# A change to a kernel

A Trainium2 kernel in raw Bass. Each change is traced through the code before it is run; then its result is given, and at the end why.

## The inputs

From the reference program:

~~~python
kernel_name = 'mk_decoder_postln_d1_seqx_r8_07e46f'
~~~

The reference program's inputs, by name, type and shape:

~~~text
x: float32 [4, 256, 256]
ctx_1024: float32 [4, 256, 128]
L0_attn_w_qkv: float32 [6144, 256]
L0_attn_w_o: float32 [256, 2048]
L0_xattn_Wq: float32 [128, 128]
L0_xattn_bq: float32 [128]
L0_xattn_Wk: float32 [128, 128]
L0_xattn_bk: float32 [128]
L0_ffn_weight: float32 [256, 256]
L0_ffn_gate_w: float32 [8, 256]
L0_ffn_A_w: float32 [8, 16, 256]
L0_ffn_B_w: float32 [8, 256, 16]
~~~

## The kernel

This version passes the check below. Parts that the changes do not touch are left out, as marked.

~~~python
from contextlib import ExitStack
import concourse.bass as bass
from concourse import mybir
F32 = mybir.dt.float32
F32R = mybir.dt.float32r
ALU = mybir.AluOpType
ACT = mybir.ActivationFunctionType
AX = mybir.AxisListType
P = 128
BATCH, SEQ, DM = 4, 256, 256
HEADS, HD, WINDOW = 16, 128, 64
CTX = 128
EXPERTS, RANK = 8, 16
# ... lines 14 to 16 left out
TOK = BATCH * SEQ
KT = DM // P
TILES = TOK // P
GROUPS = HEADS // 2
HALF = HEADS
UNITS = 2 * HALF
PAIR = 2 * SEQ
S0 = SEQ // 2
SW = 2 * S0
TW = SW + WINDOW
LOGITS = EXPERTS + EXPERTS * RANK
# ... lines 28 to 34 stand in the diff
        def sb(name, shape, dt=F32):
            return ctx.enter_context(nc.sbuf_tensor(name, shape, dt))
        def bank(name):
            return ctx.enter_context(nc.psum_tensor(name, [P, 512], F32))
        def sem(name):
            return ctx.enter_context(nc.semaphore(name))
        x_hi = sb("x_hi", [P, KT, TOK], F32R)
        x_lo = sb("x_lo", [P, KT, TOK], F32R)
        acc = sb("acc", [P, TILES, DM])
# ... lines 44 to 50 left out
        o_hi = sb("o_hi", [P, HEADS * DM], F32R)
        o_lo = sb("o_lo", [P, HEADS * DM], F32R)
# ... lines 53 to 59 left out
        head_hi = sb("head_hi", [P, 4, PAIR], F32R)
        head_lo = sb("head_lo", [P, 4, PAIR], F32R)
        energy = sb("energy", [P, BATCH, 2, SEQ])
        mix_T = sb("mix_T", [P, BATCH, 2, SEQ])
# ... lines 64 to 69 left out
        ident = ident_pad[:, P:2 * P]
        cross_w = sb("cross_w", [P, 2 * CTX + 2])
        xq_w, xk_w, xbias = cross_w[:, 0:CTX], cross_w[:, CTX:2 * CTX], cross_w[:, 2 * CTX:]
        ffn_w = sb("ffn_w", [P, KT, FW])
        lora_b = sb("lora_b", [P, DM])
# ... lines 75 to 86 left out
        moments = sb("moments", [P, 3, TILES, 2])
        spread = sb("spread", [P, 3, TILES])
        carried = sb("carried", [P, 2, TILES])
        rstd = sb("rstd", [P, 3, TILES])
        nshift = sb("nshift", [P, TILES])
# ... lines 92 to 94 left out
        ebias = sb("ebias", [P, TILES])
        lexp = sb("lexp", [P, TILES, EXPERTS])
        before = sb("before", [P, TILES, EXPERTS, 2, EXPERTS])
        rank = sb("rank", [P, TILES * EXPERTS])
        chosen = sb("chosen", [P, TILES, EXPERTS])
        gsum = sb("gsum", [P, TILES])
        ginv = sb("ginv", [P, TILES])
# ... lines 102 to 115 stand in the diff
        def lora_t(part):
            i, n = part
            return lora[:, 0, i // 2 % 2, i % 2 * P:(i % 2 + n) * P].rearrange("p (m n) -> p m n", n=P)
        def lora_tT(part):
# ... lines 120 to 134 stand in the diff
        piece_in = [sem(f"piece_in{i}") for i in range(4)]
        hi_done = [sem(f"hi_done{i}") for i in range(4)]
        lo_done = [sem(f"lo_done{i}") for i in range(4)]
        xhi_done, xlo_done, x2hi_done, x2lo_done = (
            sem(n) for n in ("xhi_done", "xlo_done", "x2hi_done", "x2lo_done"))
        zeroed, warmed = sem("zeroed"), sem("warmed")
        xproj_ready, xproj_copied = sem("xproj_ready"), sem("xproj_copied")
        energy_ready, energy_copied, xmax_done, xexp_done, xinv_done, energy_done = (
            sem(n) for n in ("energy_ready", "energy_copied", "xmax_done", "xexp_done", "xinv_done", "energy_done"))
        mix_ready, mix_copied = sem("mix_ready"), sem("mix_copied")
        q_ready, k_ready, v_ready, v_copied = (sem(n) for n in ("q_ready", "k_ready", "v_ready", "v_copied"))
        q_scaled, k_scaled, q_rotated, k_rotated = (
            sem(n) for n in ("q_scaled", "k_scaled", "q_rotated", "k_rotated"))
        scores_ready, masked_done, exp_done, rinv_done, probs_done = (
            sem(n) for n in ("scores_ready", "masked_done", "exp_done", "rinv_done", "probs_done"))
        t_ready, t_copied, o_ready = sem("t_ready"), sem("t_copied"), sem("o_ready")
        head_hi_done, head_done = sem("head_hi_done"), sem("head_done")
        y_ready, x1_summed = sem("y_ready"), sem("x1_summed")
        ln_moments = [sem(f"ln_moments{i}") for i in range(3)]
# ... lines 154 to 162 stand in the diff
                             "lora_done"))
        lT_ready, lT_copied, f_ready, x3_summed, x3_done, x3_done_act = (
            sem(n) for n in ("lT_ready", "lT_copied", "f_ready", "x3_summed", "x3_done", "x3_done_act"))
        out_done = sem("out_done")
# ... lines 167 to 169 left out
        def half(u):
            return u // HALF
        def group(u):
            return u // 2 % GROUPS
# ... lines 174 to 183 left out
        def o_part(which, g):
            return which[:, g * 2 * DM:(g + 1) * 2 * DM]
        block = ctx.enter_context(nc.Block())
        @block.sync
        def _(sp):
# ... lines 189 to 213 left out
            sp.dma_start(x_second, x_T[:, :, PAIR:2 * PAIR]).then_inc(xT2_in, 16)
            for p in range(1, UNITS - 4):
# ... lines 216 to 218 left out
                if p % 2 == 0 and p // 2 < GROUPS:
                    load_o(p // 2)
                if p == 6:
                    sp.dma_start(ffn_w[:, :, :], ffn_T).then_inc(ffn_in, 16)
                    sp.dma_start(lora_b[:, :], lora_bT).then_inc(ffn_in, 16)
                    sp.dma_start(tri[:, :], below).then_inc(ffn_in, 16)
# ... lines 225 to 231 stand in the diff
                sp.dma_start(out[:, part[0]:end(part), :], rows(part)).then_inc(out_done, 16)
            sp.wait_ge(out_done, 16 * 6)
        @block.tensor
        def _(pe):
            def three_passes(dst, w, x, first, last, **more):
                for n, (a, b) in enumerate(((0, 0), (0, 1), (1, 0))):
                    mm = pe.matmul(dst, w[a], x[b], start=first and n == 0, stop=last and n == 2, **more)
                return mm
            def tokens(u):
                return slice(half(u) * PAIR, (half(u) + 1) * PAIR)
            def project(dst, what, u):
                for k in range(KT):
                    mm = three_passes(dst[:, :], (qk_hi[:, u % 2, what, k, :], qk_lo[:, u % 2, what, k, :]),
# ... lines 245 to 250 left out
            def first_projections():
# ... lines 252 to 259 left out
                for what, (dst, ready) in enumerate(((bank_q, q_ready), (bank_k, k_ready))):
                    for k in range(KT):
                        mm = pe.matmul(dst[:, :], qk_lo[:, 0, what, k, :], x_hi[:, k, tokens(0)],
# ... lines 263 to 285 left out
            def scores(u):
# ... lines 287 to 290 left out
                for b in range(2):
                    o = b * SEQ
                    pe.matmul(bank_s[:, o:o + S0], q[:, o:o + P], k[:, o:o + P], start=True, stop=True,
                              skip_group_check=True)
                for b in range(2):
# ... lines 296 to 300 left out
                    mm = pe.matmul(bank_s[WINDOW:P, o + S0:o + SW], q[:, fourth:o + SEQ], k[:, third:o + SEQ],
                                   start=True, stop=True, skip_group_check=True)
                mm.then_inc(scores_ready, 1)
            def transposes(u):
                pe.wait_ge(probs_done, u + 1)
                wait(pe, t_copied, u)
                for b in range(2):
                    p, o = probs[:, u % 2, b, :], b * SEQ
                    pe.transpose(bank_t[:, o:o + P], p[:, S0:SW], ident)
                    mm = pe.transpose(bank_t[:, o + P:o + SEQ], p[:, 0:S0], ident)
                mm.then_inc(t_ready, 1)
            def attend(u):
                pair, j = u // 2 % 2, u % 2
                wait(pe, head_done, u)
                pe.wait_ge(v_copied, 2 * (u // 2) + 2)
                pe.wait_ge(t_copied, u + 1)
                for b in range(2):
                    o = b * SEQ
                    v = vals[:, pair, b, :, j * HD:(j + 1) * HD]
                    pe.matmul(bank_o[:, o:o + P + WINDOW], v[:, 0, :], probs_T[:, b, P:TW],
                              start=True, stop=False, skip_group_check=True)
                    mm = pe.matmul(bank_o[:, o + P:o + SEQ], v[:, 1, :], probs_T[:, b, 0:P],
# ... lines 323 to 345 stand in the diff
                w, o = (xq_w, xk_w)[n % 2], (n // 2) * PAIR
                pe.matmul(proj_bank[n][:, :], w[:, :], ctx_sb[:, o:o + PAIR],
                          start=True, stop=True).then_inc(xproj_ready, 1)
            def cross_energy(b):
                pe.wait_ge(xproj_copied, 4)
                for m in range(2):
                    o = b * SEQ
                    mm = pe.matmul(bank_o[:, m * SEQ:(m + 1) * SEQ], xq_sb[:, o + m * P:o + (m + 1) * P],
                                   xk_sb[:, o:o + SEQ], start=True, stop=True)
                mm.then_inc(energy_ready, 1)
            def cross_transposes(b):
                pe.wait_ge(energy_done, b + 1)
                for k in range(2):
                    for m in range(2):
# ... lines 360 to 387 stand in the diff
                if part == B0:
# ... lines 389 to 471 stand in the diff
            for n in range(4):
                cross_project(n)
# ... lines 474 to 496 left out
            transposes(UNITS - 2)
            out_project(UNITS - 5)
# ... lines 499 to 545 stand in the diff
                dve.wait_ge(ready, u + 1)
                wait(dve, rotated, u)
                h = HD // 2
                def both(rows):
                    return rows.rearrange("p (b n) -> p b n", b=2)
                def table(rows):
                    return rows.unsqueeze(1).to_broadcast([rows.shape[0], 2, SEQ])
# ... lines 553 to 555 left out
            def q_scale(u):
                rotate(u, q_ready, q_rotated, bank_q, 0).then_inc(q_scaled, 1)
# ... lines 558 to 580 left out
            def cross_normalise(b):
# ... lines 582 to 584 left out
                for m in range(2):
                    own = ident_pad[:, (1 - m) * P:(3 - m) * P]
                    last = dve.scalar_tensor_tensor(energy[:, b, m, :], energy[:, b, m, :], xinv[:, b, m:m + 1],
# ... lines 588 to 597 left out
            def moments_of(norm, part, summed):
                nonlocal counted
                i, n = part
                for m in range(n):
                    dve.bn_stats(stats[:, i + m, :], summed[:, m * DM:(m + 1) * DM]).then_inc(ln_stats, 1)
                counted += n
                dve.wait_ge(ln_stats, counted)
# ... lines 605 to 636 stand in the diff
                nonlocal steps
                steps += 1
                instruction.then_inc(gate_step, 1)
                return steps
            def gate_ranks(part):
                (i, n), e8, z = part, EXPERTS, end(part)
                logit = gates_sb[:, i:z, 0:e8]
                dve.wait_ge(ff_copied, z)
                largest = counted_gate(dve.tensor_reduce(nlmax[:, i:z], logit, AX.X, ALU.max, negate=True))
                dve.wait_ge(ln_rstd[1], z)
                dve.wait_ge(gate_step, largest)
                dve.tensor_tensor(ebias[:, i:z], nlmax[:, i:z], rstd[:, 1, i:z], ALU.mult).then_inc(lmax_done, n)
                for t in range(i, z):
                    other = logit[:, t - i, :].unsqueeze(1).to_broadcast([P, e8, e8])
                    mine = logit[:, t - i, :].unsqueeze(2).to_broadcast([P, e8, e8])
                    larger, equal = before[:, t, :, 0, :], before[:, t, :, 1, :]
                    compared = counted_gate(dve.tensor_tensor(equal, other, mine, ALU.is_equal))
                    dve.tensor_tensor(larger, other, mine, ALU.is_gt)
                for t in range(i, z):
                    equal = before[:, t, :, 1, :]
                    if t == i:
                        dve.wait_ge(gate_step, compared)
                    made = counted_gate(dve.tensor_tensor(
                        equal, equal, tri[:, :].rearrange("p (e f) -> p e f", f=e8), ALU.mult))
                dve.wait_ge(gate_step, made)
                return counted_gate(dve.tensor_reduce(
                    rank[:, i * e8:z * e8], before[:, i:z, :, :, :].rearrange("p m e t f -> p (m e) (t f)"),
                    AX.X, ALU.add))
            def gate_weights(part, ranked):
                (i, n), e8, z = part, EXPERTS, end(part)
                dve.wait_ge(lexp_done, z)
                dve.wait_ge(gate_step, ranked)
                for t in range(i, z):
                    made = counted_gate(dve.scalar_tensor_tensor(
                        chosen[:, t, :], rank[:, t * e8:(t + 1) * e8], 1.5, lexp[:, t, :], ALU.is_lt, ALU.mult,
                        accum_out=gsum[:, t:t + 1]))
                dve.wait_ge(gate_step, made)
                made = counted_gate(dve.reciprocal(ginv[:, i:z], gsum[:, i:z]))
                dve.wait_ge(gate_step, made)
                for t in range(i, z):
                    dve.scalar_tensor_tensor(lora_t(part)[:, t - i, :].rearrange("p (e r) -> p e r", e=e8),
                                             gates_sb[:, t, e8:LOGITS].rearrange("p (e r) -> p e r", e=e8),
                                             ginv[:, t:t + 1],
                                             chosen[:, t, :].unsqueeze(2).to_broadcast([P, e8, RANK]),
                                             ALU.mult, ALU.mult).then_inc(lora_done, 1)
            ranked_b0 = ranked_b1 = 0
            def between(p):
                nonlocal ranked_b0, ranked_b1
                if p in (4, 6, 8, 10):
                    cross_max((p - 4) // 2)
# ... lines 687 to 712 stand in the diff
            dve.memset(power[:, :], -0.5).then_inc(zeroed, 1)
            dve.memset(probs_T[P - WINDOW:P, :, 0:WINDOW], 0.0).then_inc(zeroed, 1)
            dve.memset(probs_T[0:WINDOW, :, SW:TW], 0.0).then_inc(zeroed, 1)
            dve.wait_ge(tab_in, 32)
            dve.wait_ge(xlo_done, KT)
# ... lines 718 to 721 left out
            for p in range(UNITS):
# ... lines 723 to 730 left out
                    q_scale(p + 2)
                if p + 2 < UNITS:
# ... lines 733 to 754 stand in the diff
                act.wait_ge(piece_in[u % 2], 16 * (u // 2 + 1))
                wait(act, k_ready, u - 1)
                act.activation(qk_part(qk_hi, u), staged(u % 2), ACT.Copy).then_inc(hi_done[u % 2], 1)
            def v_high(g):
                act.wait_ge(piece_in[WV], 16 * (g + 1))
                act.activation(v_part(v_hi, g), staged(WV), ACT.Copy).then_inc(hi_done[WV], 1)
            def o_high(g):
                act.wait_ge(piece_in[WO], 16 * (g + 1))
                act.activation(o_part(o_hi, g), staged(WO), ACT.Copy).then_inc(hi_done[WO], 1)
# ... lines 764 to 773 left out
            def head_high(u):
                act.wait_ge(o_ready, u + 1)
                wait(act, y_ready, 2 * (u // 2) - 2)
                act.activation(head_hi[:, u % 4, :], bank_o[:, :], ACT.Copy).then_inc(head_hi_done, 1)
            def exps(u):
                wait(act, t_ready, u - 1)
                for b in range(2):
# ... lines 781 to 783 left out
                    for c in range(2):
                        o = slice(c * S0, (c + 1) * S0)
                        last = act.activation(probs[:, u % 2, b, o], masked[:, b, o], ACT.Exp,
                                              bias=nmin[:, b, c:c + 1], scale=-1.0,
# ... lines 788 to 801 left out
            def add_bias(n):
                act.wait_ge(xproj_ready, n + 1)
                dst, o = (xq_sb, xk_sb)[n % 2], (n // 2) * PAIR
                act.activation(dst[:, o:o + PAIR], proj_bank[n][:, :], ACT.Identity,
                               bias=xbias[:, n % 2:n % 2 + 1]).then_inc(xproj_copied, 1)
# ... lines 807 to 810 left out
            def cross_exps(b):
                act.wait_ge(xmax_done, b + 1)
                for m in range(2):
                    last = act.activation(energy[:, b, m, :], energy[:, b, m, :], ACT.Exp,
                                          bias=xmax[:, b, m:m + 1], accum_out=xsum[:, b, m:m + 1])
                last.then_inc(xexp_done, 1)
            def copy_mix(b):
                act.wait_ge(mix_ready, b + 1)
                for k in range(2):
                    last = act.activation(mix_T[:, b, k, :], bank_o[:, k * SEQ:(k + 1) * SEQ], ACT.Copy,
                                          accum_out=msum[:, b, k:k + 1])
                last.then_inc(mix_copied, 1)
# ... lines 823 to 859 stand in the diff
                    act.activation(lexp[:, i, :], gates_sb[:, i, 0:EXPERTS], ACT.Exp, bias=ebias[:, i:i + 1],
                                   scale=rstd[:, 1, i:i + 1]).then_inc(lexp_done, 1)
            def copy_loraT(part):
                act.wait_ge(lT_ready, end(part))
# ... lines 864 to 902 stand in the diff
            act.activation(warm[:, 0:1], warm[:, 1:2], ACT.Exp)
# ... lines 904 to 906 left out
            act.activation(x_hi[:, 1, 0:PAIR], x_first[:, 1, :], ACT.Copy).then_inc(xhi_done, 1)
# ... lines 908 to 912 left out
            for p in range(UNITS):
# ... lines 914 to 929 left out
                if p % 2 == 0 and p // 2 + 1 < GROUPS:
                    v_high(p // 2 + 1)
                if p == 5:
                    act.wait_ge(xT2_in, 16)
                    act.activation(x_hi[:, :, PAIR:2 * PAIR], x_second, ACT.Copy).then_inc(x2hi_done, 1)
# ... lines 935 to 964 stand in the diff
        @block.gpsimd
        def _(pool):
# ... lines 967 to 988 left out
            def inverse_std(norm, part):
                nonlocal spreads
                i, z = part[0], end(part)
                pool.wait_ge(ln_moments[norm], z)
                if norm == 0:
                    pool.tensor_scalar(carried[:, 0, i:z], moments[:, 0, i:z, 1], EPS, EPS, ALU.add,
                                       ALU.mult).then_inc(ln_carried, 1)
                    return
                pool.wait_ge(ln_carried, carries[norm, i])
                pool.tensor_tensor(spread[:, norm, i:z], moments[:, norm, i:z, 1], carried[:, norm - 1, i:z],
                                   ALU.add).then_inc(ln_spread, 1)
                spreads += 1
                pool.wait_ge(ln_spread, spreads)
                pool.tensor_tensor(rstd[:, norm, i:z], spread[:, norm, i:z], power[:, 0:z - i],
                                   ALU.pow).then_inc(ln_rstd[norm], z - i)
# ... lines 1004 to 1010 stand in the diff
                    pool.tensor_scalar(nshift[:, m:m + 1], moments[:, 2, m, 0:1], rstd[:, 2, m:m + 1], -1.0,
                                       ALU.mult, ALU.mult).then_inc(ln_shift, 1)
            def centre_mix(b):
                pool.wait_ge(mix_copied, b + 1)
                pool.tensor_scalar(nmean[:, b, :], msum[:, b, :], -1.0 / DM, None, ALU.mult).then_inc(mix_mean, 1)
# ... lines 1016 to 1018 left out
                last.then_inc(mix_centred, 1)
            def add_own():
                pool.wait_ge(ffn_in, 48)
                for k in range(KT):
                    own = ffn_w[:, k, k * P:(k + 1) * P]
                    pool.tensor_tensor(own, own, ident, ALU.add).then_inc(own_added, 1)
            def between(p):
                if p == 5:
                    pool.wait_ge(x2hi_done, 1)
                    pool.tensor_tensor(x_lo[:, :, PAIR:2 * PAIR], x_second,
                                       x_hi[:, :, PAIR:2 * PAIR].bitcast(F32), ALU.subtract).then_inc(x2lo_done, 1)
                if p in (7, 9, 11, 13):
# ... lines 1031 to 1047 stand in the diff
            rotate_k(0)
            v_low(0)
# ... lines 1050 to 1053 left out
            for p in range(UNITS):
# ... lines 1055 to 1058 left out
                if p % 2 and (p - 1) // 2 < GROUPS:
                    o_low((p - 1) // 2)
                if p % 2 == 0 and p // 2 + 1 < GROUPS:
                    v_low(p // 2 + 1)
# ... lines 1063 to 1077 stand in the diff
    import concourse.bacc as bacc
    from concourse.bass_utils import run_bass_kernel_spmd
    f32 = np.float32
    a = {k: np.asarray(v) for k, v in inputs.items()}
    x = a["x"].reshape(TOK, DM)
    wqkv, inner = a["L0_attn_w_qkv"], HEADS * HD
    qk = wqkv[:2 * inner].reshape(2, GROUPS, 2, HD, KT, P)
# ... lines 1085 to 1091 stand in the diff
        "w_v": v.transpose(0, 3, 2, 1).reshape(GROUPS, P, PIECE),
        "w_o": o.transpose(1, 3, 2, 0).reshape(GROUPS, P, PIECE),
        "cross_wT": np.concatenate([a["L0_xattn_Wq"].T, a["L0_xattn_Wk"].T,
                                    np.stack([a["L0_xattn_bq"], a["L0_xattn_bk"]], axis=1)], axis=1),
        "ffn_T": np.concatenate([a["L0_ffn_weight"], a["L0_ffn_gate_w"],
                                 a["L0_ffn_A_w"].reshape(EXPERTS * RANK, DM)], axis=0)
# ... lines 1098 to 1100 left out
    half = HD // 2
# ... lines 1102 to 1127 left out
~~~

## The check

Each version is built for the chip and then run in the instruction-level simulator with its race detector on. The run must end, and the outputs must be finite and agree with the reference within bounds. A version can fail by a data race, a semaphore race, a deadlock, NaN or inf, wrong values, a read of memory that it has not written, or a refusal by the build. The simulator fills memory that was never written with NaN and refuses most reads of bytes that still belong to an earlier tile.

## Change 1, to the kernel above

~~~diff
--- before.py
+++ after.py
@@ -28,7 +28,7 @@
 FW = DM + LOGITS
 PIECE = 512
 WV, WO = 2, 3
-def build(nc, x_nat, x_T, ctx_T, w_qk, w_v, w_o, cross_wT, ffn_T, lora_bT,
+def build(nc, x_T, ctx_T, w_qk, w_v, w_o, cross_wT, ffn_T, lora_bT,
           rope_cos, rope_sin, score_mask, identity, below, out):
     ctx = ExitStack()
     with ctx:
@@ -102,14 +102,13 @@
         x_first = rope[:, 0:2, :]
         x_second = acc[:, TOK // DM:, :].rearrange("p (a b) n -> p a (b n)", a=KT)
         ctx_sb = acc[:, 0:TOK // DM, :].rearrange("p a n -> p (a n)")
-        B0, B1 = (0, 2), (2, 2)
+        sum_T = acc[:, :, :].rearrange("p a n -> p (a n)").rearrange("p (k t) -> p k t", k=KT)
+        B0, B1, B2, B3 = ((i, 2) for i in range(0, TILES, 2))
         T4, T5, T6, T7 = ((i, 1) for i in range(4, TILES))
-        T45, T67 = (4, 2), (6, 2)
         def end(part):
             return part[0] + part[1]
-        def x1_T(part):
-            i, n = part
-            return energy[:, i // 2 % 2, :, i % 2 * P:(i % 2 + n) * P]
+        def tokens_of(part):
+            return slice(part[0] * P, end(part) * P)
         def x2_T(part):
             i, n = part
             return energy[:, 2 + i // 2 % 2, :, i % 2 * P:(i % 2 + n) * P]
@@ -120,15 +119,21 @@
             i, n = part
             return lora[:, 1, i // 2 % 2, i % 2 * P:(i % 2 + n) * P]
         def rows(part):
-            return acc[:, part[0]:end(part), :]
+            home = (energy if part[0] < 4 else mix_T)[:, 0:2, :, :].rearrange("p b m n -> p (b m) n")
+            return home[:, part[0] % 4:part[0] % 4 + part[1], :]
+        carries = {(1, 0): 1, (2, 0): 2, (1, 2): 3, (2, 2): 4, (1, 4): 5, (1, 6): 6, (2, 4): 7, (2, 6): 8}
         bank_q, bank_k, bank_v, bank_o = (bank(n) for n in ("bank_q", "bank_k", "bank_v", "bank_o"))
         bank_s, bank_t = bank("bank_s"), bank("bank_t")
         bank_y = [bank("bank_y0"), bank("bank_y1")]
         proj_bank = [bank_y[0], bank_y[1], bank_o, bank_t]
-        bank_mix = {0: bank_o, 2: bank_o}
-        bank_a = {0: bank_o, 2: bank_o, 4: bank_q, 5: bank_t, 6: bank_o, 7: bank_s}
-        bank_l = bank_a | {2: bank_v}
-        bank_b = {0: bank_o, 2: bank_q, 4: bank_y[0], 5: bank_v, 6: bank_y[1], 7: bank_k}
+        bank_mix = {0: bank_o, 2: bank_o, 4: bank_s, 6: bank_k}
+        bank_l = {0: bank_o, 2: bank_v, 4: bank_s, 6: bank_k}
+        bank_r = {0: bank_o, 2: bank_o, 4: bank_o, 6: bank_y[0]}
+        bank_z = {0: bank_o, 2: bank_o, 4: bank_v, 6: bank_t}
+        bank_f = {0: bank_o, 2: bank_q, 4: bank_y[1], 6: bank_o}
+        def summed_rows(part):
+            i = part[0]
+            return bank_f[i - i % 2][:, i % 2 * DM:(i % 2 + part[1]) * DM]
         ctx_in, xT2_in, tab_in, mask_in, nat_in, ffn_in = (
             sem(n) for n in ("ctx_in", "xT2_in", "tab_in", "mask_in", "nat_in", "ffn_in"))
         xT_in = [sem(f"xT_in{k}") for k in range(KT)]
@@ -154,9 +159,8 @@
         ln_stats, ln_carried, ln_spread = sem("ln_stats"), sem("ln_carried"), sem("ln_spread")
         ln_rstd = [sem(f"ln_rstd{i}") for i in range(3)]
         ln_shift = sem("ln_shift")
-        x1T_ready, x1T_copied = sem("x1T_ready"), sem("x1T_copied")
-        xm_ready, x2_summed, x2T_ready, x2T_copied = (
-            sem(n) for n in ("xm_ready", "x2_summed", "x2T_ready", "x2T_copied"))
+        xm_ready, x2T_copied, first_rows, second_rows = (
+            sem(n) for n in ("xm_ready", "x2T_copied", "first_rows", "second_rows"))
         mix_mean, mix_centred = sem("mix_mean"), sem("mix_centred")
         own_added, ff_ready, ff_copied, lmax_done, lexp_done, gate_step, lora_done = (
             sem(n) for n in ("own_added", "ff_ready", "ff_copied", "lmax_done", "lexp_done", "gate_step",
@@ -225,7 +229,7 @@
                 if p == 8:
                     sp.wait_ge(xproj_ready, 4)
                     sp.wait_ge(x2lo_done, 1)
-                    sp.dma_start(acc[:, :, :], x_nat).then_inc(nat_in, 16)
+                    sp.dma_start(sum_T, x_T).then_inc(nat_in, 16)
             for part, done, count in ((B0, x3_done_act, 2), (B1, x3_done_act, 4), (T4, x3_done_act, 5),
                                       (T5, x3_done_act, 6), (T6, x3_done_act, 7), (T7, x3_done, 1)):
                 sp.wait_ge(done, count)
@@ -323,23 +327,19 @@
                                    start=False, stop=True, skip_group_check=True)
                 mm.then_inc(o_ready, 1)
             def out_project(u):
-                g, b, pair = group(u), u % 2, u // 2 % 2
+                g, d, pair = group(u), u % 2, u // 2 % 2
                 if loads_vo(u):
                     pe.wait_ge(lo_done[WO], g + 1)
                 pe.wait_ge(head_done, 2 * (u // 2) + 2)
-                if u == b and b < 2:
+                if u == d:
                     pe.wait_ge(xproj_copied, 2)
-                if u == HALF + b:
-                    pe.wait_ge(x1_summed, 2 * b + 2)
-                for m in range(2):
-                    c = b * SEQ + m * P
-                    for j in range(2):
-                        slot = 2 * pair + j
-                        rhs = [o_part(w, g)[:, j * DM:(j + 1) * DM] for w in (o_hi, o_lo)]
-                        mm = three_passes(bank_y[b][:, m * DM:(m + 1) * DM],
-                                          (head_hi[:, slot, c:c + P], head_lo[:, slot, c:c + P]), rhs,
-                                          g == 0 and m == 0 and j == 0, g == GROUPS - 1 and m == 1 and j == 1,
-                                          skip_group_check=True)
+                if u == HALF + d:
+                    pe.wait_ge(x1_summed, d + 1)
+                for j in range(2):
+                    slot, c = 2 * pair + j, j * DM + d * P
+                    mm = three_passes(bank_y[d][:, :], [o_part(w, g)[:, c:c + P] for w in (o_hi, o_lo)],
+                                      (head_hi[:, slot, :], head_lo[:, slot, :]),
+                                      g == 0 and j == 0, g == GROUPS - 1 and j == 1, skip_group_check=True)
                 mm.then_inc(y_ready, 1)
             def cross_project(n):
                 pe.wait_ge(ctx_in, 32)
@@ -360,28 +360,32 @@
                         c = k * SEQ + m * P
                         mm = pe.transpose(bank_o[:, c:c + P], energy[:, b, m, k * P:(k + 1) * P], ident)
                 mm.then_inc(mix_ready, 1)
-            def transpose_part(part, dst):
-                i, n = part
-                for k in range(KT):
-                    for m in range(n):
-                        c = (k * n + m) * P
-                        mm = pe.transpose(dst[:, c:c + P], acc[:, i + m, k * P:(k + 1) * P], ident)
+            def row_transposes(part, src, dst):
+                for m in range(part[1]):
+                    for k in range(KT):
+                        c = (m * KT + k) * P
+                        mm = pe.transpose(dst[:, c:c + P], src[:, k, m * P:(m + 1) * P], ident)
                 return mm
-            def x1_transposes(part):
-                pe.wait_ge(x1_summed, end(part))
-                transpose_part(part, bank_a[part[0]]).then_inc(x1T_ready, part[1])
+            def summed(part):
+                return {0: 2, 2: 2, 4: 4, 6: 5}[part[0]]
+            def rows_of_sum(part):
+                pe.wait_ge(x1_summed, summed(part))
+                row_transposes(part, sum_T[:, :, tokens_of(part)], bank_r[part[0]]).then_inc(first_rows, 2)
+            def rows_of_mixed(part):
+                pe.wait_ge(x2T_copied, end(part))
+                row_transposes(part, x2_T(part), bank_z[part[0]]).then_inc(second_rows, 2)
+            def mix_half(part, k):
+                i = part[0]
+                for c in range(KT):
+                    mm = pe.matmul(bank_mix[i][:, c * SEQ:(c + 1) * SEQ], mix_T[:, i // 2, k, c * P:(c + 1) * P],
+                                   sum_T[:, k, tokens_of(part)], start=(k == 0 and c == 0),
+                                   stop=(k == KT - 1 and c == KT - 1), skip_group_check=True)
+                return mm
             def cross_mix(part):
-                i, n = part
-                pe.wait_ge(x1T_copied, end(part))
-                pe.wait_ge(mix_centred, i // 2 + 1)
-                for m in range(n):
-                    for k in range(KT):
-                        mm = pe.matmul(bank_mix.get(i, bank_b[i])[:, m * DM:(m + 1) * DM], x1_T(part)[:, k, m * P:(m + 1) * P],
-                                       mix_T[:, i // 2, k, :], start=(k == 0), stop=(k == KT - 1))
-                mm.then_inc(xm_ready, n)
-            def x2_transposes(part):
-                pe.wait_ge(x2_summed, end(part))
-                transpose_part(part, bank_a[part[0]]).then_inc(x2T_ready, part[1])
+                pe.wait_ge(mix_centred, part[0] // 2 + 1)
+                pe.wait_ge(x1_summed, summed(part))
+                mix_half(part, 0)
+                mix_half(part, 1).then_inc(xm_ready, 2)
             def gates(part):
                 i, n = part
                 pe.wait_ge(x2T_copied, end(part))
@@ -389,83 +393,82 @@
                     pe.wait_ge(own_added, 2)
                 for m in range(n):
                     for k in range(KT):
-                        mm = pe.matmul(bank_a[i][:, m * LOGITS:(m + 1) * LOGITS],
+                        mm = pe.matmul(bank_l[i][:, m * LOGITS:(m + 1) * LOGITS],
                                        x2_T(part)[:, k, m * P:(m + 1) * P], ffn_w[:, k, DM:FW],
                                        start=(k == 0), stop=(k == KT - 1))
                 mm.then_inc(ff_ready, n)
             def lora_transposes(part):
                 i, n = part
                 pe.wait_ge(lora_done, end(part))
+                if i >= 4:
+                    pe.wait_ge(ff_copied, end(part))
                 for m in range(n):
                     mm = pe.transpose(bank_l[i][:, m * P:(m + 1) * P], lora_t(part)[:, m, :], ident)
                 mm.then_inc(lT_ready, n)
             def dense(part, m):
                 i = part[0]
                 for k in range(KT):
-                    pe.matmul(bank_b[i][:, m * DM:(m + 1) * DM], x2_T(part)[:, k, m * P:(m + 1) * P],
-                              ffn_w[:, k, 0:DM], start=(k == 0), stop=False)
+                    pe.matmul(bank_f[i][:, m * DM:(m + 1) * DM], x2_T(part)[:, k, m * P:(m + 1) * P],
+                              ffn_w[:, k, 0:DM], start=(k == 0 and m == 0), stop=False, skip_group_check=True)
             def low_rank(part, m):
-                return pe.matmul(bank_b[part[0]][:, m * DM:(m + 1) * DM], lora_tT(part)[:, m * P:(m + 1) * P],
-                                 lora_b[:, :], start=False, stop=True)
-            def feed_forward(part):
+                return pe.matmul(bank_f[part[0]][:, m * DM:(m + 1) * DM], lora_tT(part)[:, m * P:(m + 1) * P],
+                                 lora_b[:, :], start=False, stop=True, skip_group_check=True)
+            def low_ranks(part):
                 pe.wait_ge(lT_copied, end(part))
                 for m in range(part[1]):
-                    dense(part, m)
-                    mm = low_rank(part, m)
-                mm.then_inc(f_ready, part[1])
-            def last_low_rank(part):
-                pe.wait_ge(lT_copied, end(part))
-                low_rank(part, 0).then_inc(f_ready, 1)
+                    low_rank(part, m).then_inc(f_ready, 1)
             def between(p):
                 wait(pe, head_done, p - 1)
                 if p < BATCH:
                     cross_energy(p)
                 if p in (6, 8, 10, 12):
                     cross_transposes((p - 6) // 2)
-                if p == 19:
-                    x1_transposes(B0)
                 if p == 20:
                     cross_mix(B0)
                 if p == 21:
-                    x2_transposes(B0)
+                    rows_of_sum(B0)
                 if p == 22:
+                    rows_of_mixed(B0)
+                if p == 23:
                     gates(B0)
-                if p == 23:
-                    x1_transposes(B1)
                 if p == 24:
                     cross_mix(B1)
                 if p == 25:
+                    rows_of_sum(B1)
+                if p == 26:
                     lora_transposes(B0)
-                if p == 26:
-                    feed_forward(B0)
                 if p == 27:
-                    x2_transposes(B1)
+                    dense(B0, 0)
+                    dense(B0, 1)
+                    low_ranks(B0)
                 if p == 28:
+                    rows_of_mixed(B1)
+                if p == 29:
                     gates(B1)
             def bank_o_free(p):
                 if p < BATCH:
                     pe.wait_ge(energy_copied, p + 1)
                 if p in (6, 8, 10, 12):
                     pe.wait_ge(mix_copied, (p - 6) // 2 + 1)
-                if p == 19:
-                    pe.wait_ge(x1T_copied, end(B0))
                 if p == 20:
-                    pe.wait_ge(x2_summed, end(B0))
+                    pe.wait_ge(x2T_copied, end(B0))
                 if p == 21:
-                    pe.wait_ge(x2T_copied, end(B0))
+                    pe.wait_ge(ln_moments[0], end(B0))
                 if p == 22:
+                    pe.wait_ge(ln_moments[1], end(B0))
+                if p == 23:
                     pe.wait_ge(ff_copied, end(B0))
-                if p == 23:
-                    pe.wait_ge(x1T_copied, end(B1))
                 if p == 24:
-                    pe.wait_ge(x2_summed, end(B1))
+                    pe.wait_ge(x2T_copied, end(B1))
                 if p == 25:
+                    pe.wait_ge(ln_moments[0], end(B1))
+                if p == 26:
                     pe.wait_ge(lT_copied, end(B0))
-                if p == 26:
+                if p == 27:
                     pe.wait_ge(x3_summed, end(B0))
-                if p == 27:
-                    pe.wait_ge(x2T_copied, end(B1))
                 if p == 28:
+                    pe.wait_ge(ln_moments[1], end(B1))
+                if p == 29:
                     pe.wait_ge(ff_copied, end(B1))
             keep_busy()
             first_projections()
@@ -499,47 +502,41 @@
             attend(UNITS - 2)
             out_project(UNITS - 4)
             transposes(UNITS - 1)
-            pe.wait_ge(v_copied, UNITS)
-            lora_transposes(B1)
             out_project(UNITS - 3)
             attend(UNITS - 1)
             pe.wait_ge(q_scaled, UNITS)
-            feed_forward(B1)
+            dense(B1, 0)
+            dense(B1, 1)
             out_project(UNITS - 2)
             out_project(UNITS - 1)
-            pe.wait_ge(x3_summed, end(B1))
-            x1_transposes(T4)
-            x1_transposes(T5)
+            pe.wait_ge(mix_centred, BATCH)
+            pe.wait_ge(masked_done, 2 * UNITS)
+            pe.wait_ge(x1_summed, 3)
+            mix_half(B2, 0)
+            pe.wait_ge(k_scaled, UNITS)
+            mix_half(B3, 0)
             pe.wait_ge(head_done, UNITS)
-            x1_transposes(T6)
-            cross_mix(T4)
-            pe.wait_ge(masked_done, 2 * UNITS)
-            x1_transposes(T7)
+            rows_of_sum(B2)
+            mix_half(B2, 1).then_inc(xm_ready, 2)
+            rows_of_sum(B3)
+            mix_half(B3, 1).then_inc(xm_ready, 2)
             pe.wait_ge(v_copied, UNITS)
-            cross_mix(T5)
-            cross_mix(T6)
-            x2_transposes(T4)
-            x2_transposes(T5)
-            pe.wait_ge(k_scaled, UNITS)
-            cross_mix(T7)
-            gates(T4)
-            gates(T5)
-            x2_transposes(T6)
-            x2_transposes(T7)
-            dense(T4, 0)
-            gates(T6)
-            gates(T7)
-            dense(T5, 0)
-            dense(T6, 0)
-            lora_transposes(T4)
-            lora_transposes(T5)
-            dense(T7, 0)
-            last_low_rank(T4)
-            last_low_rank(T5)
-            lora_transposes(T6)
-            lora_transposes(T7)
-            last_low_rank(T6)
-            last_low_rank(T7)
+            lora_transposes(B1)
+            gates(B2)
+            low_ranks(B1)
+            rows_of_mixed(B2)
+            gates(B3)
+            pe.wait_ge(t_copied, UNITS)
+            rows_of_mixed(B3)
+            dense(B2, 0)
+            dense(B2, 1)
+            pe.wait_ge(ln_moments[0], end(B2))
+            dense(B3, 0)
+            lora_transposes(B2)
+            dense(B3, 1)
+            low_ranks(B2)
+            lora_transposes(B3)
+            low_ranks(B3)
         @block.vector
         def _(dve):
             def rotate(u, ready, rotated, src, n):
@@ -605,32 +602,28 @@
                 for m in range(i, i + n):
                     last = dve.bn_aggr(moments[:, norm, m, :], stats[:, m, :])
                 last.then_inc(ln_moments[norm], n)
-            def flat(part):
-                return rows(part).rearrange("p m n -> p (m n)")
-            def add_attention(part):
-                i, n = part
-                b, m = i // 2 % 2, i % 2
-                dve.wait_ge(y_ready, UNITS // 2 * (i // 4) + HALF - 1 + b)
-                if part == B0:
+            def add_attention(half, d, cols):
+                dve.wait_ge(y_ready, HALF * half + HALF - 1 + d)
+                if half == 0 and d == 0:
                     dve.wait_ge(nat_in, 16)
-                dve.tensor_tensor(flat(part), bank_y[b][:, m * DM:(m + n) * DM], flat(part),
-                                  ALU.add).then_inc(x1_summed, n)
+                into = sum_T[:, d, half * PAIR:(half + 1) * PAIR][:, cols]
+                dve.tensor_tensor(into, bank_y[d][:, cols], into, ALU.add).then_inc(x1_summed, 1)
             def ln1_sums(part):
-                dve.wait_ge(x1_summed, end(part))
-                moments_of(0, part, flat(part))
+                dve.wait_ge(first_rows, end(part))
+                moments_of(0, part, bank_r[part[0]])
             def ln2_sums(part):
-                dve.wait_ge(x2_summed, end(part))
-                moments_of(1, part, flat(part))
+                dve.wait_ge(second_rows, end(part))
+                moments_of(1, part, bank_z[part[0]])
             def ln3_sums(part):
                 dve.wait_ge(x3_summed, end(part))
-                moments_of(2, part, flat(part))
+                moments_of(2, part, rows(part).rearrange("p m n -> p (m n)"))
             def last_ln3_sums(part):
                 dve.wait_ge(f_ready, end(part))
-                moments_of(2, part, bank_b[part[0]][:, 0:DM])
+                moments_of(2, part, summed_rows(part))
             def norm_apply(part, summed, done):
                 i = part[0]
                 dve.wait_ge(ln_rstd[2], end(part))
-                dve.tensor_scalar(acc[:, i, :], summed, moments[:, 2, i, 0:1], rstd[:, 2, i:i + 1],
+                dve.tensor_scalar(rows(part)[:, 0, :], summed, moments[:, 2, i, 0:1], rstd[:, 2, i:i + 1],
                                   ALU.subtract, ALU.mult).then_inc(done, 1)
             steps = 0
             def counted_gate(instruction):
@@ -687,26 +680,23 @@
                 if p in (5, 7, 9, 11):
                     cross_normalise((p - 5) // 2)
                 if p == 18:
-                    add_attention(B0)
+                    add_attention(0, 0, slice(0, PAIR))
                 if p == 19:
+                    add_attention(0, 1, slice(0, PAIR))
+                if p == 21:
                     ln1_sums(B0)
-                    add_attention(B1)
-                if p == 20:
+                if p == 22:
+                    ln2_sums(B0)
+                if p == 24:
+                    ranked_b0 = gate_ranks(B0)
+                if p == 25:
+                    gate_weights(B0, ranked_b0)
                     ln1_sums(B1)
-                if p == 21:
-                    ln2_sums(B0)
-                if p == 23:
-                    ranked_b0 = gate_ranks(B0)
-                if p == 24:
-                    gate_weights(B0, ranked_b0)
-                if p == 25:
+                if p == 28:
                     ln2_sums(B1)
-                if p == 27:
                     ln3_sums(B0)
-                if p == 29:
+                if p == 30:
                     ranked_b1 = gate_ranks(B1)
-                if p == 30:
-                    gate_weights(B1, ranked_b1)
             dve.memset(warm[:, :], 0.0).then_inc(warmed, 1)
             dve.memset(average[:, :], 1.0 / DM).then_inc(zeroed, 1)
             split_x_first()
@@ -733,22 +723,20 @@
                     k_scale(p + 2)
             head_low(UNITS - 2)
             head_low(UNITS - 1)
-            add_attention(T4)
-            add_attention(T5)
+            gate_weights(B1, ranked_b1)
+            add_attention(1, 0, slice(0, PAIR))
+            add_attention(1, 1, slice(0, SEQ))
+            add_attention(1, 1, slice(SEQ, PAIR))
+            ln1_sums(B2)
+            ln1_sums(B3)
+            ln2_sums(B2)
+            ln2_sums(B3)
+            gate_weights(B2, gate_ranks(B2))
             ln3_sums(B1)
-            add_attention(T6)
-            add_attention(T7)
-            ln1_sums(T4)
-            ln1_sums(T5)
-            ln1_sums(T6)
-            ln1_sums(T7)
-            for part in (T4, T5, T6, T7):
-                ln2_sums(part)
-            gate_weights(T45, gate_ranks(T45))
-            gate_weights(T67, gate_ranks(T67))
+            gate_weights(B3, gate_ranks(B3))
             for part in (T4, T5, T6, T7):
                 last_ln3_sums(part)
-            norm_apply(T7, bank_b[7][:, 0:DM], x3_done)
+            norm_apply(T7, summed_rows(T7), x3_done)
         @block.scalar
         def _(act):
             def weight_high(u):
@@ -823,37 +811,26 @@
             def norm_apply(part, summed, done):
                 act.wait_ge(ln_shift, end(part))
                 for m in range(part[0], end(part)):
-                    act.activation(acc[:, m, :], summed(m), ACT.Identity, bias=nshift[:, m:m + 1],
+                    act.activation(rows((m, 1))[:, 0, :], summed(m), ACT.Identity, bias=nshift[:, m:m + 1],
                                    scale=rstd[:, 2, m:m + 1]).then_inc(done, 1)
             def in_rows(m):
-                return acc[:, m, :]
+                return rows((m, 1))[:, 0, :]
             def in_bank(m):
-                return bank_b[m][:, 0:DM]
-            def copy_T(src, dst, part, copied):
-                n = part[1] * P
-                act.activation(dst, src[:, 0:KT * n].rearrange("p (k n) -> p k n", k=KT),
-                               ACT.Copy).then_inc(copied, part[1])
-            def copy_x1T(part):
-                act.wait_ge(x1T_ready, end(part))
-                copy_T(bank_a[part[0]], x1_T(part), part, x1T_copied)
+                return summed_rows((m, 1))
             def copy_x2T(part):
-                act.wait_ge(x2T_ready, end(part))
-                copy_T(bank_a[part[0]], x2_T(part), part, x2T_copied)
-            def copy_sums(part, ready, src, summed):
-                act.wait_ge(ready, end(part))
-                act.activation(rows(part).rearrange("p m n -> p (m n)"), src[:, 0:part[1] * DM],
-                               ACT.Copy).then_inc(summed, part[1])
-            def copy_mixed(part):
-                act.wait_ge(ln_moments[0], end(part))
-                copy_sums(part, xm_ready, bank_mix.get(part[0], bank_b[part[0]]), x2_summed)
+                i, n = part[0], part[1] * P
+                act.wait_ge(xm_ready, end(part))
+                act.activation(x2_T(part), bank_mix[i][:, 0:KT * n].rearrange("p (k n) -> p k n", k=KT),
+                               ACT.Copy).then_inc(x2T_copied, part[1])
             def copy_fed(part):
-                act.wait_ge(ln_moments[1], end(part))
-                copy_sums(part, f_ready, bank_b[part[0]], x3_summed)
+                act.wait_ge(f_ready, end(part))
+                act.activation(rows(part).rearrange("p m n -> p (m n)"), summed_rows(part),
+                               ACT.Copy).then_inc(x3_summed, part[1])
             def copy_gates(part):
                 i, n = part
                 act.wait_ge(ff_ready, end(part))
                 act.activation(gates_sb[:, i:end(part), :].rearrange("p m n -> p (m n)"),
-                               bank_a[i][:, 0:n * LOGITS], ACT.Copy).then_inc(ff_copied, n)
+                               bank_l[i][:, 0:n * LOGITS], ACT.Copy).then_inc(ff_copied, n)
             def gate_exps(part):
                 act.wait_ge(lmax_done, end(part))
                 for i in range(part[0], end(part)):
@@ -864,39 +841,31 @@
                 act.activation(lora_tT(part), bank_l[part[0]][:, 0:part[1] * P],
                                ACT.Copy, scale=LORA_ALPHA).then_inc(lT_copied, part[1])
             def first_in(p):
-                if p == 28:
+                if p == 29:
                     norm_apply(B0, in_rows, x3_done_act)
             def between(p):
                 if p < BATCH:
                     copy_energy(p)
                 if p in (6, 8, 10, 12):
                     copy_mix((p - 6) // 2)
-                if p == 19:
-                    copy_x1T(B0)
                 if p == 20:
-                    copy_mixed(B0)
-                if p == 21:
                     copy_x2T(B0)
-                if p == 22:
+                if p == 23:
                     copy_gates(B0)
-                if p == 23:
-                    copy_x1T(B1)
                 if p == 24:
-                    copy_mixed(B1)
-                if p == 25:
+                    copy_x2T(B1)
+                if p == 26:
                     copy_loraT(B0)
-                if p == 26:
+                if p == 27:
                     copy_fed(B0)
-                if p == 27:
-                    copy_x2T(B1)
-                if p == 28:
+                if p == 29:
                     copy_gates(B1)
             def last_in(p):
                 if p in (4, 6, 8, 10):
                     cross_exps((p - 4) // 2)
-                if p == 23:
+                if p == 24:
                     gate_exps(B0)
-                if p == 29:
+                if p == 31:
                     gate_exps(B1)
             act.dma_start(stage[:, 0, :], w_qk[0, :, 0:PIECE]).then_inc(piece_in[0], 16)
             act.wait_ge(warmed, 1)
@@ -935,30 +904,18 @@
                 last_in(p)
             head_high(UNITS - 2)
             copy_probs(UNITS - 1)
+            head_high(UNITS - 1)
+            copy_x2T(B2)
+            copy_x2T(B3)
             copy_loraT(B1)
-            head_high(UNITS - 1)
+            copy_gates(B2)
             copy_fed(B1)
-            for part in (T4, T5, T6, T7):
-                copy_x1T(part)
-            copy_mixed(T4)
-            copy_mixed(T5)
-            copy_mixed(T6)
-            copy_x2T(T4)
-            copy_x2T(T5)
-            copy_mixed(T7)
-            copy_gates(T4)
-            copy_gates(T5)
-            copy_x2T(T6)
-            copy_x2T(T7)
-            gate_exps(T45)
-            copy_gates(T6)
-            copy_gates(T7)
+            copy_gates(B3)
+            gate_exps(B2)
+            copy_loraT(B2)
+            gate_exps(B3)
             norm_apply(B1, in_rows, x3_done_act)
-            copy_loraT(T4)
-            copy_loraT(T5)
-            gate_exps(T67)
-            copy_loraT(T6)
-            copy_loraT(T7)
+            copy_loraT(B3)
             norm_apply(T4, in_bank, x3_done_act)
             norm_apply(T5, in_bank, x3_done_act)
             norm_apply(T6, in_bank, x3_done_act)
@@ -1004,7 +961,6 @@
                 if norm == 1:
                     pool.tensor_scalar(carried[:, 1, i:z], spread[:, 1, i:z], EPS, None,
                                        ALU.mult).then_inc(ln_carried, 1)
-            carries = {(1, 0): 1, (1, 2): 2, (2, 0): 3, (2, 2): 4, (1, 4): 6, (1, 6): 8, (2, 4): 9, (2, 6): 10}
             def shift(part):
                 pool.wait_ge(ln_rstd[2], end(part))
                 for m in range(part[0], end(part)):
@@ -1031,17 +987,17 @@
                     centre_mix((p - 7) // 2)
                 if p == 16:
                     add_own()
-                if p == 20:
+                if p == 22:
                     inverse_std(0, B0)
-                if p == 21:
-                    inverse_std(0, B1)
-                if p == 22:
+                if p == 23:
                     inverse_std(1, B0)
                 if p == 26:
-                    inverse_std(1, B1)
-                if p == 27:
+                    inverse_std(0, B1)
+                if p == 28:
                     inverse_std(2, B0)
                     shift(B0)
+                if p == 29:
+                    inverse_std(1, B1)
             weight_low(0)
             weight_low(1)
             rotate_q(0)
@@ -1063,15 +1019,15 @@
                 between(p)
                 if p + 2 < UNITS:
                     rotate_q(p + 2)
+            inverse_std(0, B2)
+            inverse_std(0, B3)
+            inverse_std(1, B2)
+            inverse_std(1, B3)
             inverse_std(2, B1)
             shift(B1)
-            for part in (T4, T5, T6, T7):
-                inverse_std(0, part)
-            inverse_std(1, T45)
-            inverse_std(1, T67)
-            inverse_std(2, T45)
-            shift(T45)
-            inverse_std(2, T67)
+            inverse_std(2, B2)
+            shift(B2)
+            inverse_std(2, B3)
             shift(T6)
 def kernel(**inputs):
     import numpy as np
@@ -1085,7 +1041,6 @@
     v = wqkv[2 * inner:].reshape(GROUPS, 2 * HD, KT, P)
     o = a["L0_attn_w_o"].reshape(DM, GROUPS, 2, HD)
     lay = {
-        "x_nat": x.reshape(TILES, P, DM).transpose(1, 0, 2),
         "x_T": x.reshape(TOK, KT, P).transpose(2, 1, 0),
         "ctx_T": a["ctx_1024"].reshape(TOK, CTX).T,
         "w_qk": qk.transpose(1, 5, 2, 0, 4, 3).reshape(GROUPS, P, 2 * PIECE),
~~~

### Trace

1. Hunks in order.
- Signature: `x_nat` goes, also from `lay`.
- Views: `sum_T` lays `acc` out as [128, 2, 1024]; parts B2, B3; `rows` moves to `energy[:, 0:2]` and `mix_T[:, 0:2]`.
- `carries` is renumbered; bank maps become `bank_mix`, `bank_l`, `bank_r`, `bank_z`, `bank_f`.
- Semaphores `first_rows`, `second_rows` are added; `x1T_*`, `x2_summed`, `x2T_ready` go.
- SP: `x_T` is loaded into `sum_T`.
- PE: `out_project` is transposed; row transposes, `mix_half`, `gates` on `bank_l`, `low_ranks`; loop and tail are rescheduled.
- DVE, ACT and Pool are rescheduled to match.

2. Load. `sum_T` overlays `ctx_sb` and `x_second`. SP keeps `xproj_ready, 4` and `x2lo_done, 1`; Pool produces the latter after `x2hi_done`. All readers have ended, and the first `add_attention` waits `nat_in, 16`.

3. `out_project`. The stationary operand is `o_part` columns `c = j*DM + d*P`, 128 wide; the moving one is `head_hi[:, slot, :]`, 512 wide; the output is one full bank, 128 of the DM rows by tokens. Start comes at g=0, j=0, first pass only. For d=0, u = 0, 2, ..., 14; u=14 brings `y_ready` to 15, and `HALF*half + HALF - 1 + d` = 15. The others are 16, 31 and 32. At u=16 PE waits `x1_summed` 1, at u=17 it waits 2. These match.

4. `x1_summed` runs 1, 2, 3, 4, 5. `summed` gives 2, 2, 4, 5. `mix_half(B2, 0)` reads only k=0 and waits 3, which is (1, 0) whole. Its start is given once per bank; the c=1 columns find cleared bits and overwrite, then k=1 adds, as the Trainium skill states for `first_mm`. The algebra is out[c, tok] = sum over k of mix_T[k, c] * sum_T[k, tok], the old product transposed.

5. Pool's carries. Production order is (0,B0)=1, (1,B0)=2, (0,B1)=3, (1,B1)=4, (0,B2)=5, (0,B3)=6, (1,B2)=7, (1,B3)=8. Demands 1, 2, 3, 4, 5, 6, 7, 8 in the dict match each producer.

6. Deadlock in the loop? PE p=21 `rows_of_sum(B0)` feeds DVE p=21; p=22 likewise feeds `ln2_sums`. Pool p=23 gives `ln_rstd[1]` 2, ACT p=23 gives `ff_copied` 2, DVE p=24 ranks, ACT p=24 does exps, DVE p=25 weighs, PE p=26 transposes, ACT p=26 copies, PE p=27 adds low rank, ACT p=27 copies, DVE p=28 sums. PE p=28 then 29 feeds DVE p=30 and ACT p=31. No step points backward. In the tail, `lora_transposes(B1)` needs `lora_done` 4 from DVE's first tail work; `gates(B2)` needs `x2T_copied` 6, which ACT issues before `copy_loraT(B1)`. It closes.

7. Buffer reuse. `x2_T(B2)` reuses `energy[:, 2]`: ACT writes after `xm_ready` 6, a matmul later than B0's PE reads, and MATMULs complete in order. `rows(T4..T7)` in `mix_T[:, 0:2]` hold batches 0 and 1, already consumed; B2 and B3 use 2 and 3.

8. Banks in the tail. `bank_s` waits `masked_done`, `bank_k` waits `k_scaled`, `bank_o` waits `head_done`, `bank_y[0]` waits `x1_summed` 5, `bank_t` waits `t_copied`. `dense(B3, 0)` in `bank_o` waits `ln_moments[0]` 6, so DVE has left `bank_r[4]`. `rows_of_mixed(B2)` in `bank_v` follows `lT_copied` 4 in `low_ranks(B1)`. All close.

9. `gates(B1)` at p=29 now writes `bank_l[2]`, which is `bank_v`; the old code wrote `bank_o`. Its only waits are `x2T_copied` and those of `between`. Is a value projection pending there? `attend(30)` needs `v_copied` 32, and the loop's projection lines are left out. The wait `pe.wait_ge(v_copied, UNITS)` stands in the tail only, after this write. This stays open, as a possible overwrite of uncopied values.

10. Do tiles that share a bank overlap? `bank_f[4]` is `bank_y[1]` for T4 and T5, `bank_f[6]` is `bank_o` for T6 and T7; the old map had four banks. `low_ranks` issues `low_rank(part, m).then_inc(f_ready, 1)` for each m. For B3, m=0 brings `f_ready` to 7, then PE writes `bank_o[:, 256:512]`. DVE runs `last_ln3_sums(T6)`, waits `f_ready` 7 and reads `bank_o[:, 0:256]`. No wait puts that read after the second matmul.

11. Does another wait close it? Before T6, DVE waits `f_ready` 5 and 6 and its own `ln_stats`; none counts low rank m=1 of B3. For B0 and B1, `copy_fed` waits `end(part)` and is safe. For B2 the shape is the same: `f_ready` 5 lets DVE read `bank_y[1]` while m=1 writes columns 256 to 511. `lexp_done` 8 comes after `copy_loraT(B2)` on ACT, but that only precedes the matmuls and does not follow them.

12. The columns are disjoint, but the Trainium skill's page on PSUM says a TensorE write and a VectorE read of one bank and quadrant collide even then, and asks for guards by bank. Both accesses span all four quadrants.

13. The end repeats it with two readers. ACT `norm_apply(T6, in_bank, ...)` reads `bank_o[:, 0:256]` after `ln_shift` 7, and DVE `norm_apply(T7, summed_rows(T7), ...)` reads `bank_o[:, 256:512]` after `ln_rstd[2]` 8. Neither waits for the other; the same page counts reads against reads.

14. Timing of step 10. After `lora_done` 8, PE transposes B3, ACT copies and PE adds low rank, while DVE does T4 and T5. The two chains are of similar length, so an overlap at T6 is plausible; no order forbids it.

15. Weighing. Counts, algebra, shapes and waits elsewhere hold. The bank sharing of T4/T5 and T6/T7 with a per-tile `f_ready` is unordered on the printed lines; `gates(B1)` in `bank_v` adds a second possible conflict. Both are races, with no NaN or deadlock ahead of them. The forecast is a PSUM bank conflict in the tail; doubt remains whether the detector counts disjoint columns of one bank.

Verdict before the run: it fails with a data race (chance of passing: 35 in 100).

### Result

The version failed with a data race.

~~~text
PsumBankConflict: PSUM bank conflict (core 0): PE WRITE(bank_v) and the earlier Activation READ(bank_v) both use PSUM bank 2, partitions 0-31, and nothing orders them: the earlier instruction is Activation instruction #463 and engine PE is only synchronized with Activation instructions through #456.
Prior Instruction I-4068 : ACT Activation wait:S[o_ready]>=26 out=[dt.float32@vals_set+512:[[2048, 128], [1, 512]]] in=[dt.float32@bank_v_set:[[512, 128], [1, 512]], 0, 1, 0] func=ActivationFunctionType.Copy  update:S[v_copied]++1
Current Instruction I-2026 :  PE Matmult wait:S[x2T_copied]>=4 out=[dt.float32@bank_v_set:[[512, 128], [1, 136]]] in=[dt.float32@ffn_w_set+256:[[784, 128], [1, 136]], dt.float32@energy_set+1536:[[2048, 128], [1, 128]]] start_tensor_calc=True stop_tensor_calc=False tile_size=(128, 128) tile_position=(0, 0) 
~~~

## Trying a fix

Step 9 found it: PE's x2T_copied 4 matmul is `gates(B1)`, the `bank_v` read Activation #463; PE knows only #456. The gates need `bank_o` again, which `bank_o_free(29)` already guards with `ff_copied`; a wait would leave later projections unguarded. Steps 10 and 13 need ordering too.

~~~diff
--- before.py
+++ after.py
@@ -129,4 +129,5 @@
         bank_mix = {0: bank_o, 2: bank_o, 4: bank_s, 6: bank_k}
         bank_l = {0: bank_o, 2: bank_v, 4: bank_s, 6: bank_k}
+        bank_g = bank_l | {2: bank_o}
         bank_r = {0: bank_o, 2: bank_o, 4: bank_o, 6: bank_y[0]}
         bank_z = {0: bank_o, 2: bank_o, 4: bank_v, 6: bank_t}
@@ -394,5 +395,5 @@
                 for m in range(n):
                     for k in range(KT):
-                        mm = pe.matmul(bank_l[i][:, m * LOGITS:(m + 1) * LOGITS],
+                        mm = pe.matmul(bank_g[i][:, m * LOGITS:(m + 1) * LOGITS],
                                        x2_T(part)[:, k, m * P:(m + 1) * P], ffn_w[:, k, DM:FW],
                                        start=(k == 0), stop=(k == KT - 1))
@@ -417,5 +418,6 @@
                 pe.wait_ge(lT_copied, end(part))
                 for m in range(part[1]):
-                    low_rank(part, m).then_inc(f_ready, 1)
+                    mm = low_rank(part, m)
+                mm.then_inc(f_ready, part[1])
             def between(p):
                 wait(pe, head_done, p - 1)
@@ -737,4 +739,5 @@
             for part in (T4, T5, T6, T7):
                 last_ln3_sums(part)
+            dve.wait_ge(x3_done_act, 7)
             norm_apply(T7, summed_rows(T7), x3_done)
         @block.scalar
@@ -831,5 +834,5 @@
                 act.wait_ge(ff_ready, end(part))
                 act.activation(gates_sb[:, i:end(part), :].rearrange("p m n -> p (m n)"),
-                               bank_l[i][:, 0:n * LOGITS], ACT.Copy).then_inc(ff_copied, n)
+                               bank_g[i][:, 0:n * LOGITS], ACT.Copy).then_inc(ff_copied, n)
             def gate_exps(part):
                 act.wait_ge(lmax_done, end(part))
~~~

`gates(B1)` now follows the pattern of `gates(B0)`: `bank_o` is released by `head_done` 28 before and by `ff_copied` 4 after. `f_ready` still ends at 8 but rises only when both tiles of a bank are written. `x3_done_act` reaches 7 at T6, independent of T7's apply, so no cycle appears. The left-out loop order and other tail banks remain the risk; a pass is likely. Chance of passing: 82 in 100.

The patched version passed the check.

The run confirms that the version with all the hunks passes; it was not run on a chip. Moving the gates back cures the reported fault and gives up only their place in `bank_v`. The hunks for `f_ready` and `x3_done_act` were not tested alone; they give up two overlaps, statistics of T4 or T6 beside the second low-rank product and T6's apply beside T7's. "a wait would leave later projections unguarded" guesses at left-out lines: in change 1 too `bank_o_free(29)` waits for `ff_copied` 4, so only a projection issued between the gates and that wait could be unguarded. That the gates need `bank_o` is therefore not shown by the printed lines; it is one cure.

## Why change 1 failed

The deciding rule, from the PSUM page of the Trainium skill: a TensorE write and a ScalarE read of one bank and quadrant need an order, as the hardware does not arbitrate. Before change 1, `gates` took `bank_a[2]`, that is `bank_o`, and `lora_transposes(B1)` reached `bank_v` only behind `pe.wait_ge(v_copied, UNITS)`. If the two overlapped on a chip, the copy could read wrong data, and a write that came first would replace values not yet copied; whether they overlap there was not run.

The trace in hindsight. The outcome was reached chiefly by another cause, steps 10 to 13; the reported one is step 9, left open because the projection lines are not printed, and ranked second. False is step 15's forecast, "a PSUM bank conflict in the tail": the reported write stands inside the loop, at `p == 29`.

Recounted, `y_ready` 15, 16, 31, 32, the carries 1 to 8 and `f_ready` 7 hold. Step 14's timing is a guess. Step 6 is inexact in calling `gate_weights(B1, ranked_b1)` DVE's first tail work: two `head_low` calls stand before it, and its conclusion does not change.

The result settles step 9. The two accesses share columns 0 to 135, so step 15's doubt about disjoint columns stays open. The T4/T5 and T6/T7 sharing was shown as a fault by no run: the first stopped at an earlier conflict, and the patched version orders those accesses.

To carry over. When an access moves to another PSUM bank, as here by merging two bank maps, list the accesses that other engines make to the same quadrants of the new bank around that point of the schedule. Check that each is ordered with the moved access, by a wait that is already there or by a new one; a wait before a later user of the bank does not cover it.
